# A change to a kernel

A Trainium2 kernel in raw Bass. Each change is traced through the code before it is run; then its result is given, and at the end why.

## The inputs

The reference program's inputs, by name, type and shape:

~~~text
L0_attn_x: float32 [1, 1024, 512]
L0_attn_wq_a: float32 [128, 512]
L0_attn_q_a_ln_w: float32 [128]
L0_attn_wq_b: float32 [4096, 128]
L0_attn_wkv_a: float32 [96, 512]
L0_attn_kv_a_ln_w: float32 [32]
L0_attn_wkv_b: float32 [6144, 32]
L0_attn_wo: float32 [512, 4096]
L0_ffn_gate_w: int32 [1376, 512]
L0_ffn_gate_s: float32 [1]
L0_ffn_up_w: int32 [1376, 512]
L0_ffn_up_s: float32 [1]
L0_ffn_down_w: int32 [512, 1376]
L0_ffn_down_s: float32 [1]
L0_c: float32 [1, 512]
L0_wmod: float32 [512, 3072]
~~~

## The kernel

This version passes the check below. Parts that the changes do not touch are left out, as marked.

~~~python
import concourse.bass as bass
from concourse import mybir
from concourse.alu_op_type import AluOpType as ALU
from contextlib import ExitStack
import math
import numpy as np
F32 = mybir.dt.float32
F32R = mybir.dt.float32r
BF16 = mybir.dt.bfloat16
I32 = mybir.dt.int32
ACT = mybir.ActivationFunctionType
AX = mybir.AxisListType
P = 128
S, D, H = 1024, 512, 32
R, L, HALF = 128, 32, 32
NOPE, VD = 64, 128
I = 1376
G, HG = 8, 4
KR = 2 * HALF + L
KD = D // P
NS = S // P
QB = 512
NQB = S // QB
# ... lines 24 to 27 left out
MASKED = -1e30
STEPS = [(qb, kt) for qb in range(NQB) for kt in range((qb + 1) * QB // P)]
# ... lines 30 to 36 stand in the diff
def maxima_parts():
    parts = []
    for qt in range(NS):
        for lo in range(0, (qt + 1) * P, 512):
# ... lines 41 to 47 stand in the diff
    return (NOPE + 2 * HALF) ** -0.5 * m * m
def width(s):
    qb, kt = STEPS[s]
    return min(QB, (qb + 1) * QB - kt * P)
def units_of(s):
    return width(s) // P
def first_tile(s):
    return (STEPS[s][0] + 1) * QB // P - units_of(s)
EXPS = [(s, i, min(2, units_of(s) - i)) for s in range(NSTEP) for i in range(0, units_of(s), 2)]
NEXP = len(EXPS)
# ... lines 58 to 63 stand in the diff
    def __init__(self, sem):
        self.c, self.small, self.rope, self.tables, self.wa = (
            sem("c_loaded"), sem("small_loaded"), sem("rope_loaded"), sem("tables_loaded"), sem("wa_loaded"))
        self.x = [sem("x_half0"), sem("x_half1")]
        self.wm = [sem(f"wmod{n}_loaded") for n in range(6)]
        self.w, self.xr, self.wv = sem("weights_loaded"), sem("x_reloaded"), sem("wv_loaded")
        self.wo = [sem("wo_even_loaded"), sem("wo_odd_loaded")]
        self.const, self.one, self.silu, self.scb = sem("constants"), sem("bias_row"), sem("silu_c"), sem("scb")
        self.m, self.mc = sem("mod_products"), sem("mod_copied")
        self.mv, self.sq, self.rs, self.xn = sem("moments"), sem("roots"), sem("rstd"), sem("x_normal")
        self.wah, self.wal = sem("wa_high"), sem("wa_low")
        self.tr, self.full, self.hi, self.lo = sem("h_turned"), sem("h_full"), sem("h_high"), sem("h_low")
        self.pj, self.ss, self.rt, self.inv = sem("projected"), sem("squares"), sem("rms_roots"), sem("rms_inverse")
# ... lines 77 to 89 stand in the diff
            sem("attn_high"), sem("attn_low"), sem("products"), sem("products_gated"), sem("residual"))
        self.mv2, self.sq2, self.rs2, self.xn2 = sem("moments2"), sem("roots2"), sem("rstd2"), sem("x_normal2")
        self.tr2, self.full2, self.hi2, self.lo2 = sem("h2_turned"), sem("h2_full"), sem("h2_high"), sem("h2_low")
        self.fw = [sem("ffn_even_loaded"), sem("ffn_odd_loaded")]
        self.fh, self.fl, self.fdh, self.fdl = sem("ffn_high"), sem("ffn_low"), sem("down_high"), sem("down_low")
        self.fg, self.fu, self.fsg, self.fhid = sem("gate"), sem("up"), sem("silu_gate"), sem("hidden")
        self.hh, self.hl = sem("hidden_high"), sem("hidden_low")
        self.y2, self.yr2, self.ot = sem("down"), sem("down_gated"), sem("out_tile")
        self.st = [sem("stored_even"), sem("stored_odd")]
class Memory:
    def __init__(self, nc):
        self.nc = nc
# ... lines 102 to 108 stand in the diff
        self.cT = take("cT", [P, KD])
        self.silu_c = take("silu_c", [P, KD])
# ... lines 111 to 120 stand in the diff
        rest = self.at
        self.KH = take("KH", [P, S], F32R)
        self.KL = take("KL", [P, S], F32R)
        self.V = take("V", [P, NS, L])
# ... lines 125 to 127 left out
        self.sin = take("sin", [P, S])
        self.cos = take("cos", [P, S])
        big = self.at
        self.PR = take("PR", [P, 3, HG, QB])
        self.RD = take("RD", [P, QB])
        self.inverse = take("inverse", [P, QB // L])
        self.RT = take("RT", [P, 4, 512])
        self.RE = take("RE", [P, 2, 512])
        self.WP = take("WP", [P, 2 * P])
        self.WN = take("WN", [NOPE, HG, R])
        self.WK = take("WK", [NOPE, HG, L])
# ... lines 139 to 149 stand in the diff
        self.WAL = take("WAL", [P, KD, ROWS], F32R)
        self.xn = take("xn", [P, 2, D])
# ... lines 152 to 161 left out
        self.key = take("key", [P, 2, KR])
        assert self.at <= rest
        self.at = late
        self.WI = take("WI", [P, 2, 2, KD, P], I32)
        self.DI = take("DI", [P, 2, D], I32)
        self.at = big
# ... lines 168 to 172 left out
        self.at = big
        self.DH = take("DH", [P, NCH, D], F32R)
        self.DL = take("DL", [P, NCH, D], F32R)
        self.at = rest
        self.Y2 = take("Y2", [P, 2, D])
        self.OT = take("OT", [P, 2, D])
# ... lines 179 to 193 stand in the diff
        self.HH, self.HL = [[self.hidden_part(hl, b) for b in range(2)] for hl in range(2)]
    def take(self, name, shape, dt=F32):
        size = 2 if dt == BF16 else 4
        for n in shape[1:]:
            size *= n
        offset = self.at
        self.at += (size + 31) // 32 * 32
# ... lines 201 to 207 stand in the diff
        return self.key[:, b].rearrange("p (n c) -> p c n", c=3)
    def slot(self, s):
        qb, kt = STEPS[s]
# ... lines 211 to 226 stand in the diff
        places += [(0.06 + 0.1 * m, ("fold", m), 1.3) for m in range(G)]
        places += [(0.3 + 0.3 * n, ("gate", n), 2.5) for n in range(2)]
    else:
        places += maxima_places()
# ... lines 231 to 261 stand in the diff
    places += [(place + 0.15, (name[0], name[1], "next"), 0) for place, name, _ in QUERY_PLACES]
    places += [(0.1 + 0.35 * n + 0.08 * k, ("modrow", n, k), 0) for n in range(2) for k in range(KD)]
    return [name for _, name, _ in sorted(places, key=lambda x: x[0])]
TABLES = [window_table(w) for w in range(G)]
PROLOGUE = prologue_table()
BANKED = ("w", "even", "odd", "lat", "part", "rows", "den", "fold")
def side_turns():
    order = [(name[0], 0) + name[1:] for _, name, _ in QUERY_PLACES]
# ... lines 270 to 280 stand in the diff
    kind = name[0]
    g = w + 2 if kind in ("w", "even", "odd", "lat", "split") else w + 1 if kind in ("part", "join", "rows") else w
    if kind in ("den", "inv", "norm") and name[1] == 1:
        g = w - 1
    return (kind, g) + name[1:]
TURN = side_turns()
DEN0 = {w: TURN[("den", w, 0)] for w in range(G)}
# ... lines 288 to 295 stand in the diff
        sp.dma_start(M.PR[:, n % 3], t["wmod"][MOD_ORDER[n]]).then_inc(S_.wm[n], 16)
    def load_weights(g):
        if g > 0:
            sp.wait_ge(S_.wl, g)
# ... lines 300 to 315 stand in the diff
            sp.wait_ge(S_.side, TURN[("fold", G - 1, m - 2)] + 1)
        sp.dma_start(M.WO[m % 2], t["wo"][m].rearrange("p (h d) -> p h d", h=HG)).then_inc(S_.wo[m % 2], 16)
# ... lines 318 to 325 left out
    for dst, name in ((M.lnq, "lnq"), (M.lnkv, "lnkv"), (M.ffn_s, "ffn_s")):
        sp.dma_start(dst[:], t[name]).then_inc(S_.small, 16)
    sp.dma_start(M.rope_k[:], t["rope_k"]).then_inc(S_.rope, 16)
    for n in (2, 3, 4):
        load_mod(n)
    sp.dma_start(M.cos[:], t["cos"]).then_inc(S_.tables, 16)
# ... lines 332 to 353 stand in the diff
    load_chunk(1)
    for ch in range(2, NCH):
        sp.wait_ge(S_.fl, ch - 1)
        sp.wait_ge(S_.fdl, ch - 1)
# ... lines 358 to 364 left out
def pe_program(nc, M, PS, S_):
# ... lines 366 to 378 left out
        ins = pe.matmul(PS[:, 3 + n, :], M.scb[:, k, :], M.PR[:, (4 + n) % 3, k, :], start=(k == 0), stop=(k == KD - 1))
# ... lines 380 to 389 left out
    def project_inputs(st):
# ... lines 391 to 396 left out
        for n, (h, w) in enumerate(((M.hH, M.WAH), (M.hL, M.WAH), (M.hH, M.WAL))):
            for k in range(KD):
                ins = pe.matmul(PS[:, 2 + b, 0:ROWS], h[:, b, k, :], w[:, k, :], start=(n == 0 and k == 0),
                                stop=(n == 2 and k == KD - 1))
        ins.then_inc(S_.pj, 1)
    def turn_latents(st):
# ... lines 403 to 405 left out
            pe.wait_ge(S_.ql, st - 1)
        pe.transpose(PS[:, 4 + b, 0:P], M.qn[:, b, :], M.ident[:])
# ... lines 408 to 414 stand in the diff
        pe.wait_ge(S_.w, 48 * (g + 1))
        for h in ((0, 1), (2,), (3,))[i]:
            ins = pe.matmul(bank[:, h * L:(h + 1) * L], M.WN[:, h, :], M.WK[:, h, :], start=True, stop=True)
        ins.then_inc(S_.side, 1)
    def project_queries(kind, g, hf):
        block = ("even", "odd", "lat").index(kind)
        cols = slice(hf * 512, hf * 512 + 512)
        bank = side_bank(TURN[(kind, g, hf)])
        pe.wait_ge(S_.wl, g + 1)
        for k, (w, q) in enumerate(((M.WH, M.QNH), (M.WL, M.QNH), (M.WH, M.QNL))):
            ins = pe.matmul(bank, w[:, block * P:(block + 1) * P], q[:, cols], start=(k == 0), stop=(k == 2))
        ins.then_inc(S_.side, 1)
    def maxima_part(g, k):
# ... lines 428 to 436 stand in the diff
            ins = pe.matmul(corner, M.identb[:], M.maskb[:].unsqueeze(1).broadcast_to([P, n, P]), start=False, stop=True)
        ins.then_inc(S_.side, 1)
# ... lines 439 to 451 stand in the diff
        pe.wait_ge(S_.wv, 16)
        pe.wait_ge(S_.wo[m % 2], 16 * (m // 2 + 1))
        for h in range(HG):
            ins = pe.matmul(bank[h * L:(h + 1) * L, :], M.WV[:, m, h, :], M.WO[m % 2][:, h, :], start=True, stop=True)
        ins.then_inc(S_.side, 1)
    def side(key):
        kind, g = key[0:2]
        if kind == "w":
            fold_nope(g, key[2])
        elif kind in ("even", "odd", "lat"):
            project_queries(kind, g, key[2])
        elif kind == "part":
            maxima_part(g, key[2])
        elif kind == "rows":
            maxima_rows(g)
        elif kind == "den":
            denominator(g, key[2])
        elif kind == "fold":
            fold_values(key[2])
    def scores(w, s, i):
        qb, kt = STEPS[s]
        e = FIRST_EXP[s] + i // 2
        turn = NEXP * w + e
        if i % 2 == 0 and turn >= 2:
            pe.wait_ge(S_.p, turn - 1)
# ... lines 477 to 490 stand in the diff
        qb, kt = STEPS[s]
        wd = width(s)
        pe.wait_ge(S_.p, NEXP * w + LAST_EXP[s] + 1)
        if kt == 0 and 2 * w + qb > 0:
            pe.wait_ge(S_.o, 2 * w + qb)
        for h in range(HG):
            ins = pe.matmul(PS[h * L:(h + 1) * L, 4, QB - wd:QB], M.V[:, kt, :], M.slot(s)[:, h, 0:wd],
                            start=(kt == 0), stop=(kt == blocks_of(qb) - 1))
        ins.then_inc(S_.pv, 1)
# ... lines 500 to 504 left out
    for st in range(NS + 3):
        if st < NS:
            turn_inputs(st)
        if 0 <= st - 1 < NS:
# ... lines 509 to 515 stand in the diff
    columns = [(n, d) for n in (2, 3) for d in range(KD)]
    for _, name, _ in QUERY_PLACES:
# ... lines 518 to 523 left out
    for name in PROLOGUE:
        if name[0] == "modrow":
            mod_rows(name[1], name[2])
        else:
# ... lines 528 to 548 stand in the diff
        pe.wait_ge(S_.al, st + 1)
        if st >= 2:
            pe.wait_ge(S_.yr, st - 1)
        for n, (a, w) in enumerate(((M.AH, M.MH), (M.AL, M.MH), (M.AH, M.ML))):
            for g in range(G):
                ins = pe.matmul(PS[:, b, :], a[:, b, g, :], w[:, g, :], start=(n == 0 and g == 0), stop=(n == 2 and g == G - 1))
        ins.then_inc(S_.y, 1)
    def turn_hidden(st):
        b = st % 2
        pe.wait_ge(S_.xn2, st + 1)
        if st >= 2:
            pe.wait_ge(S_.full2, st - 1)
# ... lines 561 to 567 stand in the diff
            turn_hidden(st - 1)
    def gate_up(ch):
# ... lines 570 to 573 left out
        for w, hf in ((0, 0), (1, 0), (0, 1), (1, 1)) if ch == 0 else ((0, 0), (0, 1), (1, 0), (1, 1)):
            if ch == 0 and w == 0:
                pe.wait_ge(S_.lo2, NS // 2 * (hf + 1))
            for n, (a, h) in enumerate(((M.FH, M.h2H), (M.FL, M.h2H), (M.FH, M.h2L))):
                for k in range(KD):
                    ins = pe.matmul(PS[0:m, 4 * b + 2 * w + hf, :], a[:, b, w, k, 0:m],
# ... lines 580 to 603 left out
def act_program(nc, t, M, PS, S_):
    act = nc.scalar
    xt = t["x"].rearrange("(n p) d -> p n d", p=P)
    for hf in range(2):
# ... lines 608 to 613 left out
    for hf in range(2):
# ... lines 615 to 631 left out
        bank = PS[:, 2 + b, :]
# ... lines 633 to 640 left out
    def latents_high(st):
        b = st % 2
        cols = slice(st * P, (st + 1) * P)
        bank = PS[:, 4 + b, :]
# ... lines 645 to 647 left out
    for st in range(NS + 3):
# ... lines 649 to 651 left out
            roots(st - 2)
        if 0 <= st - 3 < NS:
# ... lines 654 to 666 stand in the diff
        if key[0] == "w" and key[2] == 2:
            weights_high(key[1])
        elif key[0] == "split":
            split_high(key[1], key[2])
    def exponentials(w, e):
        s, i, n = EXPS[e]
        qb, kt = STEPS[s]
        turn = NEXP * w + e
        act.wait_ge(S_.sc, turn + 1)
        if i == 0 and kt == 0:
            if w > 0:
                act.wait_ge(S_.side, (DEN0, DEN1)[qb][w - 1] + 1)
        elif i == 0:
            j = ADDS.index(s)
            before = NSTEP * w + ADDS[j - 2] - (NSTEP if j < 2 else 0)
# ... lines 682 to 688 stand in the diff
    def empty(w, qb):
        act.wait_ge(S_.pv, NSTEP * w + (4 if qb == 0 else NSTEP))
        act.activation(M.out_of(w, qb), PS[:, 4, :], ACT.Copy).then_inc(S_.o, 1)
    for _, name, _ in QUERY_PLACES:
        side((name[0], 0) + name[1:])
    for name in PROLOGUE:
        if name[-1] == "next":
# ... lines 696 to 720 stand in the diff
            act.wait_ge(S_.y, st - 1)
        act.activation(M.AH[:, st % 2], M.attn[:, :, st * P:(st + 1) * P], ACT.Copy).then_inc(S_.ah, 1)
# ... lines 723 to 726 left out
    def modulate2(st):
# ... lines 728 to 731 left out
        for d in range(KD):
            ins = act.activation(M.full2[:, b, d, :], PS[:, 2 + b, d * P:(d + 1) * P], ACT.Identity,
                                 scale=M.mod_col[:, 2, d:d + 1], bias=M.mod_col[:, 3, d:d + 1])
# ... lines 735 to 741 stand in the diff
            attn_high(st + 1)
        if st > 0:
# ... lines 744 to 793 left out
def dve_program(nc, M, PS, S_):
    dve = nc.vector
    n_mv = 0
    for hf in range(2):
# ... lines 798 to 804 left out
        dve.reciprocal(M.rstd[:, half], M.rstd[:, half]).then_inc(S_.rs, 1)
    dve.wait_ge(S_.small, 48)
# ... lines 807 to 813 stand in the diff
        dve.wait_ge(S_.m, n + 1)
        dve.tensor_scalar(M.mod_col[:, n, :], dst, 1.0 if n % 2 == 0 else 0.0, None, ALU.add).then_inc(S_.mc, 1)
# ... lines 816 to 836 left out
        bank = PS[:, 2 + b, :]
# ... lines 838 to 853 left out
        cols = slice(st * P, (st + 1) * P)
        bank = PS[:, 4 + b, :]
# ... lines 856 to 869 left out
    def weights_folded(g, i):
        turn = TURN[("w", g, i)]
        h0, h1 = ((0, 2), (2, 3), (3, 4))[i]
        if i == 0:
            dve.wait_ge(S_.w, 48 * (g + 1))
            if g > 0:
                dve.wait_ge(S_.wl, g)
# ... lines 877 to 883 stand in the diff
        half = 2 * g + hf
        dve.wait_ge(S_.side, turn + 1)
# ... lines 886 to 900 stand in the diff
            dve.tensor_tensor(M.RE[:, 1, :], M.RT[:, 2, :], M.RT[:, 3, :], ALU.add).then_inc(S_.re, 1)
# ... lines 902 to 946 stand in the diff
                      M.inverse[:].unsqueeze(2).broadcast_to([P, QB // L, L])).then_inc(S_.rd, 1)
    def fold_copied(m):
        turn = TURN[("fold", G - 1, m)]
        dve.wait_ge(S_.side, turn + 1)
        if m == 0:
            dve.wait_ge(S_.sc, NEXP * (G - 1))
# ... lines 953 to 959 stand in the diff
        dve.scalar_tensor_tensor(out=size, in0=gate[:], scalar=-1.0, in1=gate[:], op0=ALU.mult, op1=ALU.max).then_inc(S_.gt, 1)
        dve.tensor_scalar(twice, gate[:], 0.0, 2.0, ALU.is_ge, ALU.mult).then_inc(S_.gt, 1)
# ... lines 962 to 966 left out
    def side(key):
        kind, g = key[0:2]
        if kind == "w":
            weights_folded(g, key[2])
        elif kind == "even":
            even(g, key[2])
        elif kind == "odd":
            odd(g, key[2])
        elif kind == "lat":
            latent(g, key[2])
        elif kind == "split" and g == 0:
            split_low_first(key[2])
        elif kind == "part":
            part_reduced(g, key[2])
        elif kind == "join":
            join(g)
        elif kind == "rows":
            rows_copied(g)
        elif kind == "den":
            sums_copied(g, key[2])
        elif kind == "inv":
            invert(g, key[2])
        elif kind == "fold":
            fold_copied(key[2])
        elif kind == "gate":
            floor_gate(key[2])
    def add(w, s):
        qb, kt = STEPS[s]
        wd = width(s)
        j = ADDS.index(s)
        dve.wait_ge(S_.p, NEXP * w + LAST_EXP[s] + 1)
# ... lines 998 to 1006 stand in the diff
        side((name[0], 0) + name[1:])
        if len(columns) > 4:
            n, d = columns.pop(0)
# ... lines 1010 to 1012 left out
    for name in PROLOGUE:
        if name[0] == "modrow":
            if name[2] == KD - 1:
                gate_copied(name[1])
# ... lines 1017 to 1037 stand in the diff
                          ALU.subtract).then_inc(S_.al, 1)
    def gated(st):
# ... lines 1040 to 1124 left out
def pool_program(nc, M, S_):
# ... lines 1126 to 1142 left out
    pool.memset(M.identb[:], 0.0).then_inc(S_.mask, 1)
    pool.memset(M.maskb[:], 0.0).then_inc(S_.mask, 1)
    pool.wait_ge(S_.mask, 2)
    pool.affine_select(out=M.identb[:], in_=M.identb[:], compare_op=ALU.not_equal, fill=1.0, base=0,
# ... lines 1147 to 1164 stand in the diff
    def normalise(w, qb):
        pool.wait_ge(S_.o, 2 * w + qb + 1)
        pool.wait_ge(S_.rd, 2 * (2 * w + qb + 1))
        pool.tensor_tensor(M.out_of(w, qb), M.out_of(w, qb), M.RD[:], ALU.mult).then_inc(S_.no, 1)
    def side(key):
        kind, g = key[0:2]
        if kind == "w" and key[2] == 2:
            weights_low(g)
        elif kind == "odd" and g > 0:
            rotate(g, key[2])
        elif kind == "split" and g > 0:
# ... lines 1176 to 1213 stand in the diff
        pool.wait_ge(S_.yr, st + 1)
        pool.tensor_tensor(M.x1[:, st, :], M.x1[:, st, :], M.Y[:, st % 2], ALU.add).then_inc(S_.yg, 1)
        if st > 0:
            pool.wait_ge(S_.hi2, st)
            cols = slice((st - 1) * P, st * P)
# ... lines 1219 to 1221 left out
    cols = slice((NS - 1) * P, NS * P)
# ... lines 1223 to 1230 left out
def build(nc, t, out):
    with ExitStack() as top:
        S_ = Signals(lambda name: top.enter_context(nc.semaphore(name)))
        PS = top.enter_context(nc.psum_tensor("PS", [P, 8, 512], F32))
        M = Memory(nc)
# ... lines 1236 to 1248 left out
    keep = 1.0 - ramp
    extra = 1.0 / base ** (np.arange(0, dim, 2, dtype=np.float32) / dim)
    inv = extra / factor * (1.0 - keep) + extra * keep
# ... lines 1252 to 1272 left out
        "cos": np.tile(cosT, (4, 1)),
        "sin": np.tile(sinT, (4, 1)),
# ... lines 1275 to 1295 left out
~~~

## The check

Each version is built for the chip and then run in the instruction-level simulator with its race detector on. The run must end, and the outputs must be finite and agree with the reference within bounds. A version can fail by a data race, a semaphore race, a deadlock, NaN or inf, wrong values, a read of memory that it has not written, or a refusal by the build. The simulator fills memory that was never written with NaN and refuses most reads of bytes that still belong to an earlier tile. The race detector takes semaphore waits and drains, with what follows from them, as order. Queue order serves between TensorE's matmuls and transposes, except in the row-tile case below; on another engine it does not order a compute instruction's write after an earlier compute instruction's read, whatever the distance. It also counts as data races, when nothing orders them, two engines on one PSUM bank and 32-partition quadrant, reads included; two matmuls from different row tiles of one tiling mode into one bank and quadrant; and two Pool instructions in which different Q7 cores both read or both write the same 16 partitions, the cores being counted from each operand's start partition. A wait on an engine's compute instruction covers its earlier compute instructions. Most reads of SBUF or PSUM bytes last written under another tensor's name are refused, padding included.

## Change 1, to the kernel above

~~~diff
--- before.py
+++ after.py
@@ -30,7 +30,6 @@
 NSTEP = len(STEPS)
 ADDS = [s for s in range(NSTEP) if STEPS[s][1] > 0]
 NADD = len(ADDS)
-POOL_HEADS = 2
 ROWS = R + KR + 2 * HALF
 KV = R + 2 * HALF
 MOD_ORDER = [1, 0, 4, 3, 2, 5]
@@ -41,7 +40,7 @@
             w = min(512, (qt + 1) * P - lo)
             n = 512 // w
             parts += [(qt, lo, w, h, n) for h in range(0, HG, n)]
-    return sorted(parts, key=lambda part: part[3] + part[4])
+    return sorted(parts, key=lambda part: (part[0] >= NS // 2, part[3] + part[4]))
 PARTS = maxima_parts()
 def softmax_scale():
     m = 0.1 * math.log(128.0) + 1.0
@@ -58,6 +57,15 @@
 FIRST_EXP = [min(e for e in range(NEXP) if EXPS[e][0] == s) for s in range(NSTEP)]
 LAST_EXP = [max(e for e in range(NEXP) if EXPS[e][0] == s) for s in range(NSTEP)]
 DIAGONALS = [s for s in range(NSTEP) if first_tile(s) == STEPS[s][1]]
+UNITS = [(s, i) for s in range(NSTEP) for i in range(units_of(s))]
+NUNIT = len(UNITS)
+VALUE_LAG, ADD_LAG = 3, 2
+def due(n, lag):
+    return [((n - lag) // NUNIT * -1, s) for s in range(NSTEP) if UNITS.index((s, units_of(s) - 1)) == (n - lag) % NUNIT]
+VALUES = [due(n, VALUE_LAG) for n in range(NUNIT)]
+SUMS = [due(n, ADD_LAG) for n in range(NUNIT)]
+LATE_VALUES = [s for n in range(NUNIT) for ago, s in VALUES[n] if ago]
+LATE_SUMS = [s for n in range(NUNIT) for ago, s in SUMS[n] if ago]
 def blocks_of(qb):
     return (qb + 1) * QB // P
 class Signals:
@@ -77,13 +85,13 @@
         self.cr, self.kr, self.t2 = sem("latents_read"), sem("key_made"), sem("latents_turned")
         self.qh, self.ql = sem("latents_high"), sem("latents_low")
         self.wf, self.wh, self.wl = sem("w_folded"), sem("w_high"), sem("w_low")
-        self.side, self.free = sem("side_filled"), sem("side_free")
+        self.side, self.free = sem("side_filled"), [sem(f"side_bank{b}_free") for b in range(3)]
         self.re, self.th, self.lh, self.tl = sem("rotated"), sem("rot_high"), sem("latent_high"), sem("rot_low")
-        self.q = [sem(f"q_sent{h}") for h in range(HG)]
+        self.q = [[sem(f"q_half{hf}_sent{h}") for h in range(HG)] for hf in range(2)]
         self.nm, self.nd = sem("maxima_joined"), sem("maxima_sent")
         self.mask = sem("masks")
         self.sc, self.p, self.pv = sem("scores"), sem("weights"), sem("values")
-        self.ad, self.ae = sem("pool_added"), sem("dve_added")
+        self.ad = sem("added")
         self.o, self.rd, self.no = sem("values_copied"), sem("sums_inverted"), sem("values_normal")
         self.mh, self.gt = sem("fold_high"), sem("gate_floor")
         self.ah, self.al, self.y, self.yr, self.yg = (
@@ -102,7 +110,7 @@
         self.at = 16512
         take = self.take
         self.ident = take("ident", [P, P])
-        self.ones = take("ones", [P, P])
+        self.ones = take("ones", [P, L])
         self.gate_a = take("gate_a", [P, D])
         self.gate_b = take("gate_b", [P, D])
         self.lnq = take("lnq", [P, 1])
@@ -111,10 +119,14 @@
         self.ffn_s = take("ffn_s", [P, 3])
         self.mod_col = take("mod_col", [P, 4, KD])
         self.eps = take("eps", [P, 2])
+        moments = self.at
+        self.NMa = take("NMa", [P, 2, HG, NS // 2])
+        self.NMb = take("NMb", [P, HG, NS // 2])
+        self.at = moments
         self.stats = take("stats", [P, NS, 6])
         self.mv = take("mv", [P, NS, 2])
         self.rstd = take("rstd", [P, NS])
-        self.Q = take("Q", [P, 2, 2, HG, S], F32R)
+        self.Q = take("Q", [P, 2, 2, NQB, HG, QB], F32R)
         self.TQ = take("TQ", [P, 3, 2, S], F32R)
         wide = self.at
         self.wide = take("wide", [P, NC, S])
@@ -139,11 +151,11 @@
         self.WF = take("WF", [P, 3 * P])
         self.WH = take("WH", [P, 3 * P], F32R)
         self.WL = take("WL", [P, 3 * P], F32R)
-        self.NMa = take("NMa", [P, HG, NS])
-        self.NMb = take("NMb", [P, HG, NS // 2])
         self.NM = take("NM", [HG * NS, P], F32R)
         self.identb = take("identb", [P, P], BF16)
         self.maskb = take("maskb", [P, P], BF16)
+        self.mask = take("mask", [P, P], F32R)
+        self.identr = take("identr", [P, P], F32R)
         self.at = wide
         self.WA = take("WA", [P, KD, ROWS])
         self.WAH = take("WAH", [P, KD, ROWS], F32R)
@@ -179,15 +191,16 @@
         assert self.at <= late
         self.x1 = self.TQ[:, 0:2].bitcast(F32).rearrange("p b l (n d) -> p (b l n) d", d=D)
         self.wo_slot = self.TQ[:, 2].bitcast(F32)
-        self.MH = self.Q[:, 0, 0].rearrange("p h (n d) -> p (h n) d", d=D)
-        self.ML = self.Q[:, 0, 1].rearrange("p h (n d) -> p (h n) d", d=D)
-        self.h2H, self.h2L = self.Q[:, 1, 0], self.Q[:, 1, 1]
+        self.MH = self.Q[:, 0, 0].rearrange("p f h q -> p (f h) q")
+        self.ML = self.Q[:, 0, 1].rearrange("p f h q -> p (f h) q")
+        self.h2H, self.h2L = [self.Q[:, 1, hl].rearrange("p f h q -> p (f h q)").rearrange("p (k s) -> p k s", s=S)
+                              for hl in range(2)]
         self.attn = self.wide[:, 0:G, :]
         self.SUM = [self.wide[:, G:G + 2, :].rearrange("p c (h q) -> p (c h) q", q=QB), self.PR[:, 2]]
         self.scb = self.RD[:].rearrange("p (k n) -> p k n", k=KD)
         self.WO = [self.RT[:], self.wo_slot.rearrange("p l (n d) -> p (l n) d", d=D)]
         self.WV = self.RE[:].rearrange("p a (g h l) -> p (a g) h l", h=HG, l=L)
-        self.FH, self.FL = [self.Q[:, 0, hl].rearrange("p h s -> p (h s)")
+        self.FH, self.FL = [self.Q[:, 0, hl].rearrange("p f h q -> p (f h q)")
                             .rearrange("p (b w k m) -> p b w k m", b=2, w=2, k=KD) for hl in range(2)]
         self.SG = self.wo_slot[:, 0, :]
         self.hid_rest = self.wo_slot[:, 1, :]
@@ -201,7 +214,7 @@
         assert self.at <= 229344, name
         return self.nc.alloc_sbuf_tensor_at(name, shape, dt, offset=offset)
     def hidden_part(self, hl, b):
-        whole = self.Q[:, b, hl].rearrange("p h s -> p (h s)")
+        whole = self.Q[:, b, hl].rearrange("p f h q -> p (f h q)")
         lo = whole.shape[1] // 2 if b == 0 else 0
         return whole[:, lo:lo + NCH * P].rearrange("p (c n) -> p c n", n=P)
     def key_parts(self, b):
@@ -211,16 +224,16 @@
         return self.SUM[qb] if kt == 0 else self.PR[:, ADDS.index(s) % 2]
     def out_of(self, g, qb):
         return self.attn[:, g, qb * QB:(qb + 1) * QB]
-QUERY_PLACES = [(0.13, ("w", 0), 0.5), (0.14, ("w", 1), 0.15), (0.15, ("w", 2), 0.15), (0.25, ("even", 0), 1.2),
-                (0.28, ("odd", 0), 1.2), (0.36, ("lat", 0), 1.3), (0.40, ("split", 0), 0.0),
-                (0.54, ("even", 1), 1.2), (0.57, ("odd", 1), 1.2), (0.65, ("lat", 1), 1.3), (0.75, ("split", 1), 0.0)]
-WINDOW_US = 56.0
+QUERY_PLACES = [(0.10, ("w", 0), 0.5), (0.105, ("w", 1), 0.15), (0.11, ("w", 2), 0.15), (0.26, ("even", 0), 1.2),
+                (0.29, ("odd", 0), 1.2), (0.34, ("lat", 0), 1.3), (0.38, ("split", 0), 0.0),
+                (0.47, ("even", 1), 1.2), (0.50, ("odd", 1), 1.2), (0.55, ("lat", 1), 1.3), (0.60, ("split", 1), 0.0)]
+WINDOW_US = 57.0
 SLACK = 0.04
 def maxima_places():
     cost = [0.14 + w * n / 960 for _, _, w, _, n in PARTS]
-    begin, end = 0.1, 0.80
+    begin, end = 0.04, 0.78
     places = [(begin + (end - begin) * sum(cost[:k]) / sum(cost), ("part", k), cost[k]) for k in range(len(PARTS))]
-    return places + [(end + 0.01, ("join",), 0.1), (end + 0.02, ("rows",), 0.3)]
+    return places + [(end + 0.02, ("join",), 0.1), (end + 0.07, ("rows",), 0.3)]
 def window_table(w):
     places = []
     if w == G - 1:
@@ -231,31 +244,22 @@
         if w < G - 2:
             places += QUERY_PLACES
     if w > 0:
-        places += [(0.09, ("den", 1), 0.7), (0.10, ("inv", 1), 0.8), (0.17, ("norm", 1), 0.0)]
-    total = sum(width(s) for s in range(NSTEP))
-    table = {}
-    place = free = 0.0
-    for s in range(NSTEP + 1):
-        spots = [(("s", s, i), 3 * P / 4, None) for i in range(units_of(s))] if s < NSTEP else []
-        if s > 0:
-            if s == NSTEP:
-                spots.append(("last", 0, 1))
-            spots.append((("v", s - 1), width(s - 1) / 8, None))
-        if s == NSTEP:
-            spots.append(("end", 0, 0))
-        for spot, cost, keep in spots:
-            if spot[0] == "v" and s - 1 in ADDS:
-                free = max(free, place) + ((HG - POOL_HEADS) * width(s - 1) / 850 + 0.07) / WINDOW_US
-            place += cost / total
-            places.sort(key=lambda x: x[0])
-            names = table.setdefault(spot, [])
-            while places and (len(places) > keep if keep is not None else max(places[0][0], free - SLACK) <= place):
-                _, name, busy = places.pop(0)
-                names.append(name)
-                free = max(free, place) + busy / WINDOW_US
-        if s == 4:
-            places.append((place + 0.04, ("den", 0), 0.7))
-            places += [(place + 0.05, ("inv", 0), 0.8), (place + 0.12, ("norm", 0), 0.0)]
+        places += [(0.15, ("den", 1), 0.7), (0.16, ("inv", 1), 0.8), (0.24, ("norm", 1), 0.0)]
+    places += [(0.42, ("den", 0), 0.7), (0.43, ("inv", 0), 0.8), (0.50, ("norm", 0), 0.0)]
+    places.sort(key=lambda x: x[0])
+    table = []
+    free = 0.0
+    for n in range(NUNIT):
+        place = (n + 1) / NUNIT
+        for ago, s in SUMS[n]:
+            if s in ADDS:
+                free = max(free, place) + (HG * width(s) / 960 + 0.07) / WINDOW_US
+        names = []
+        while places and (n == NUNIT - 1 or max(places[0][0], free - SLACK) <= place):
+            _, name, busy = places.pop(0)
+            names.append(name)
+            free = max(free, place) + busy / WINDOW_US
+        table.append(names)
     return table
 def prologue_table():
     places = [(place, name, 0) for place, name, _ in maxima_places()]
@@ -270,11 +274,8 @@
     for name in PROLOGUE:
         order.append((name[0], 1, name[1]) if name[-1] == "next" else (name[0], 0) + name[1:])
     for w in range(G):
-        for s in range(NSTEP + 1):
-            units = [("s", s, i) for i in range(units_of(s))] if s < NSTEP else ["last"]
-            for spot in units + [("v", s - 1)]:
-                order += [of_window(w, name) for name in TABLES[w].get(spot, [])]
-        order += [of_window(w, name) for name in TABLES[w]["end"]]
+        for names in TABLES[w]:
+            order += [of_window(w, name) for name in names]
     order.append(("den", G - 1, 1))
     return {key: n for n, key in enumerate(key for key in order if key[0] in BANKED)}
 def of_window(w, name):
@@ -288,8 +289,12 @@
 DEN1 = {w: TURN[("den", w, 1)] for w in range(G)}
 def bank_of(turn):
     return 5 + turn % 3
+def freed(key):
+    return TURN[key] // 3 + 1
 def sp_program(nc, t, out, M, S_):
     sp = nc.sync
+    def wait_free(engine, key):
+        engine.wait_ge(S_.free[TURN[key] % 3], freed(key))
     def load_mod(n):
         if n >= 3:
             sp.wait_ge(S_.m, n - 2)
@@ -300,16 +305,17 @@
         sp.dma_start(M.WP[:], t["wq_pe"][g]).then_inc(S_.w, 16)
         sp.dma_start(M.WN[:].rearrange("p h r -> p (h r)"), t["wq_nope"][g]).then_inc(S_.w, 16)
         sp.dma_start(M.WK[:].rearrange("p h r -> p (h r)"), t["wk"][g]).then_inc(S_.w, 16)
-    def send_queries(g):
-        sp.wait_ge(S_.tl, 2 * (g + 1))
+    def send_queries(g, hf):
+        cols = slice(hf * QB, hf * QB + QB)
+        sp.wait_ge(S_.tl, 2 * g + hf + 1)
         if g > 1:
-            sp.wait_ge(S_.sc, NEXP * (g - 1))
+            sp.wait_ge(S_.sc, NEXP * (g - 2) + (FIRST_EXP[4] if hf == 0 else NEXP))
         for h in range(HG):
-            sp.dma_start(M.Q[0:KR, g % 2, :, h, :].bitcast(F32),
-                         M.TQ[h * L:(h + 1) * L].bitcast(F32)).then_inc(S_.q[h], 16)
+            sp.dma_start(M.Q[0:KR, g % 2, :, hf, h, :].bitcast(F32),
+                         M.TQ[h * L:(h + 1) * L, :, :, cols].bitcast(F32)).then_inc(S_.q[hf][h], 16)
     def send_maxima(g):
-        sp.wait_ge(S_.free, TURN[("rows", g)] + 1)
-        sp.dma_start(M.Q[KR:KR + 1, g % 2, 0, :, :].rearrange("p h (n q) -> p (h n) q", q=P).bitcast(F32),
+        wait_free(sp, ("rows", g))
+        sp.dma_start(M.Q[KR:KR + 1, g % 2, 0].rearrange("p f h (n q) -> p (f h n) q", q=P).bitcast(F32),
                      M.NM[:].bitcast(F32)).then_inc(S_.nd, 16)
     def load_wo(m):
         if m >= 2:
@@ -332,22 +338,29 @@
     sp.dma_start(M.sin[:], t["sin"]).then_inc(S_.tables, 16)
     load_weights(0)
     sp.wait_ge(S_.one, 1)
-    send_queries(0)
+    send_queries(0, 0)
+    send_queries(0, 1)
     load_weights(1)
     load_mod(5)
+    send_queries(1, 0)
     send_maxima(0)
-    for w in range(G - 1):
+    for w in range(G):
         if w < G - 2:
             load_weights(w + 2)
-        send_queries(w + 1)
+        if w < G - 1:
+            send_queries(w + 1, 1)
+        if w < G - 2:
+            send_queries(w + 2, 0)
         if w == G - 2:
-            for h in range(HG):
-                sp.wait_ge(S_.q[h], 16 * G)
+            for hf in range(2):
+                for h in range(HG):
+                    sp.wait_ge(S_.q[hf][h], 16 * G)
             sp.dma_start(M.x1, t["x"].rearrange("(n p) d -> p n d", p=P)).then_inc(S_.xr, 16)
             sp.dma_start(M.RE[:].rearrange("p a b -> p (a b)"), t["wv"]).then_inc(S_.wv, 16)
             load_wo(0)
             load_wo(1)
-        send_maxima(w + 1)
+        if w < G - 1:
+            send_maxima(w + 1)
     for m in range(2, G):
         load_wo(m)
     load_chunk(0)
@@ -408,7 +421,7 @@
         pe.transpose(PS[0:KR, 4 + b, P:2 * P], M.key[:, b, :], M.ident[:]).then_inc(S_.t2, 1)
     def side_bank(turn):
         if turn >= 3:
-            pe.wait_ge(S_.free, turn - 2)
+            pe.wait_ge(S_.free[turn % 3], turn // 3)
         return PS[:, bank_of(turn), :]
     def fold_nope(g, i):
         bank = side_bank(TURN[("w", g, i)])
@@ -428,9 +441,10 @@
         qt, lo, w, h0, n = PARTS[k]
         bank = side_bank(TURN[("part", g, k)])
         diagonal = (qt + 1) * P == lo + w
+        qs = slice(qt % 4 * P, qt % 4 * P + P)
         for i in range(n):
-            pe.wait_ge(S_.q[h0 + i], 16 * (g + 1))
-            ins = pe.matmul(bank[:, i * w:(i + 1) * w], M.Q[0:KR, g % 2, 0, h0 + i, qt * P:(qt + 1) * P],
+            pe.wait_ge(S_.q[qt // 4][h0 + i], 16 * (g + 1))
+            ins = pe.matmul(bank[:, i * w:(i + 1) * w], M.Q[0:KR, g % 2, 0, qt // 4, h0 + i, qs],
                             M.KH[0:KR, lo:lo + w], start=(i == 0), stop=(i == n - 1 and not diagonal))
         if diagonal:
             corner = bank[:, 0:n * w].rearrange("p (h k) -> p h k", k=w)[:, :, w - P:]
@@ -439,13 +453,12 @@
     def maxima_rows(g):
         bank = side_bank(TURN[("rows", g)])
         pe.wait_ge(S_.nm, g + 1)
-        pe.transpose(bank[0:HG * NS, 0:P], M.NMa[:].rearrange("p h n -> p (h n)"), M.ident[:]).then_inc(S_.side, 1)
+        pe.transpose(bank[0:HG * NS, 0:P], M.NMa[:].rearrange("p f h n -> p (f h n)"), M.ident[:]).then_inc(S_.side, 1)
     def denominator(w, qb):
         bank = side_bank((DEN0, DEN1)[qb][w])
         pe.wait_ge(S_.ad, NADD * w + (3 if qb == 0 else NADD))
-        pe.wait_ge(S_.ae, NADD * w + (3 if qb == 0 else NADD))
         for h in range(HG):
-            ins = pe.matmul(bank[h * L:(h + 1) * L, :], M.ones[:, 0:L], M.SUM[qb][:, h, :], start=True, stop=True)
+            ins = pe.matmul(bank[h * L:(h + 1) * L, :], M.ones[:], M.SUM[qb][:, h, :], start=True, stop=True)
         ins.then_inc(S_.side, 1)
     def fold_values(m):
         bank = side_bank(TURN[("fold", G - 1, m)])
@@ -477,14 +490,15 @@
         if s == 0 and i == 0:
             pe.wait_ge(S_.nd, 16 * (w + 1))
         ks = slice(kt * P, (kt + 1) * P)
-        qs = slice((first_tile(s) + i) * P, (first_tile(s) + i + 1) * P)
+        q0 = (first_tile(s) + i) * P - qb * QB
+        qs = slice(q0, q0 + P)
         dst = PS[:, 2 * (turn % 2) + i % 2, :]
-        pe.matmul(dst, M.KH[0:KR + 1, ks], M.Q[0:KR + 1, w % 2, 0, :, qs], start=True, stop=False)
-        pe.matmul(dst, M.KL[0:KR, ks], M.Q[0:KR, w % 2, 0, :, qs], start=False, stop=False)
         diagonal = i == 0 and s in DIAGONALS
-        ins = pe.matmul(dst, M.KH[0:KR, ks], M.Q[0:KR, w % 2, 1, :, qs], start=False, stop=not diagonal)
+        pe.matmul(dst, M.KH[0:KR + 1, ks], M.Q[0:KR + 1, w % 2, 0, qb, :, qs], start=True, stop=False)
+        pe.matmul(dst, M.KL[0:KR, ks], M.Q[0:KR, w % 2, 0, qb, :, qs], start=False, stop=False)
+        ins = pe.matmul(dst, M.KH[0:KR, ks], M.Q[0:KR, w % 2, 1, qb, :, qs], start=False, stop=not diagonal)
         if diagonal:
-            ins = pe.matmul(dst, M.maskb[:], M.identb[:].unsqueeze(1).broadcast_to([P, HG, P]), start=False, stop=True)
+            ins = pe.matmul(dst, M.mask[:], M.identr[:].unsqueeze(1).broadcast_to([P, HG, P]), start=False, stop=True)
         if i + 1 == EXPS[e][1] + EXPS[e][2]:
             ins.then_inc(S_.sc, 1)
     def values(w, s):
@@ -509,7 +523,7 @@
             project_inputs(st - 1)
         if 0 <= st - 3 < NS:
             turn_latents(st - 3)
-    pe.wait_ge(S_.mask, 4)
+    pe.wait_ge(S_.mask, 6)
     pe.wait_ge(S_.one, 1)
     pe.wait_ge(S_.ql, NS)
     pe.wait_ge(S_.scb, 1)
@@ -528,21 +542,15 @@
             side((name[0], 1, name[1]) if name[-1] == "next" else (name[0], 0) + name[1:])
     pe.wait_ge(S_.mc, 6)
     for w in range(G):
-        for s in range(NSTEP + 1):
-            if s < NSTEP:
-                for i in range(units_of(s)):
-                    scores(w, s, i)
-                    for name in TABLES[w].get(("s", s, i), []):
-                        side(of_window(w, name))
-            if s == NSTEP:
-                for name in TABLES[w]["last"]:
-                    side(of_window(w, name))
-            if s > 0:
-                values(w, s - 1)
-                for name in TABLES[w].get(("v", s - 1), []):
-                    side(of_window(w, name))
-        for name in TABLES[w]["end"]:
-            side(of_window(w, name))
+        for n, (s, i) in enumerate(UNITS):
+            scores(w, s, i)
+            for ago, before in VALUES[n]:
+                if ago <= w:
+                    values(w - ago, before)
+            for name in TABLES[w][n]:
+                side(of_window(w, name))
+    for s in LATE_VALUES:
+        values(G - 1, s)
     denominator(G - 1, 1)
     def products(st):
         b = st % 2
@@ -561,7 +569,8 @@
         for d in range(KD):
             ins = pe.transpose(PS[:, 2 + b, d * P:(d + 1) * P], M.xn2[:, b, d * P:(d + 1) * P], M.ident[:])
         ins.then_inc(S_.tr2, 1)
-    pe.wait_ge(S_.free, len(TURN))
+    for b in range(3):
+        pe.wait_ge(S_.free[b], (len(TURN) + 2 - b) // 3)
     for st in range(NS):
         products(st)
         if st > 0:
@@ -654,13 +663,14 @@
             latents_high(st - 3)
     def weights_high(g):
         act.wait_ge(S_.wf, g + 1)
-        act.wait_ge(S_.free, TURN[("w", g, 2)] + 1)
+        for i in range(3):
+            act.wait_ge(S_.free[TURN[("w", g, i)] % 3], freed(("w", g, i)))
         act.activation(M.WH[:], M.WF[:], ACT.Copy).then_inc(S_.wh, 1)
     def split_high(g, hf):
         cols = slice(hf * 512, hf * 512 + 512)
-        if hf == 0 and g > 0:
+        if g > 0:
             for h in range(HG):
-                act.wait_ge(S_.q[h], 16 * g)
+                act.wait_ge(S_.q[hf][h], 16 * g)
         act.wait_ge(S_.re, 2 * (2 * g + hf) + 2)
         act.activation(M.TQ[:, 0:2, 0, cols], M.RE[:], ACT.Copy).then_inc(S_.th, 1)
     def side(key):
@@ -682,7 +692,6 @@
             if before > 0:
                 act.wait_ge(S_.pv, before + 1)
                 act.wait_ge(S_.ad, NADD * w + j - 1)
-                act.wait_ge(S_.ae, NADD * w + j - 1)
         banks = PS[:, 2 * (turn % 2):2 * (turn % 2) + n, :].rearrange("p u (h q) -> p u h q", q=P)
         tiles = M.slot(s)[:, :, i * P:(i + n) * P].rearrange("p h (u q) -> p u h q", q=P)
         act.activation(tiles, banks, ACT.Exp).then_inc(S_.p, 1)
@@ -696,25 +705,16 @@
             side((name[0], 1, name[1]))
     act.wait_ge(S_.mc, 6)
     for w in range(G):
-        for s in range(NSTEP + 1):
-            if s < NSTEP:
-                for i in range(units_of(s)):
-                    e = FIRST_EXP[s] + i // 2
-                    if i + 1 == EXPS[e][1] + EXPS[e][2]:
-                        exponentials(w, e)
-                    for name in TABLES[w].get(("s", s, i), []):
-                        side(of_window(w, name))
-            if s == NSTEP:
-                for name in TABLES[w]["last"]:
-                    side(of_window(w, name))
-            if s > 0:
-                for name in TABLES[w].get(("v", s - 1), []):
-                    side(of_window(w, name))
-            if s == 4:
-                empty(w, 0)
-        for name in TABLES[w]["end"]:
-            side(of_window(w, name))
-        empty(w, 1)
+        for n, (s, i) in enumerate(UNITS):
+            e = FIRST_EXP[s] + i // 2
+            if i + 1 == EXPS[e][1] + EXPS[e][2]:
+                exponentials(w, e)
+            for ago, before in VALUES[n]:
+                if ago <= w and before in (3, NSTEP - 1):
+                    empty(w - ago, STEPS[before][0])
+            for name in TABLES[w][n]:
+                side(of_window(w, name))
+    empty(G - 1, 1)
     def attn_high(st):
         act.wait_ge(S_.no, 2 * (G - 1) + st * P // QB + 1)
         if st >= 2:
@@ -735,7 +735,6 @@
         ins.then_inc(S_.full2, 1)
     act.wait_ge(S_.pv, NSTEP * G)
     act.wait_ge(S_.ad, NADD * G)
-    act.wait_ge(S_.ae, NADD * G)
     attn_high(0)
     for st in range(NS):
         if st < NS - 1:
@@ -807,7 +806,8 @@
     dve.wait_ge(S_.const, 5)
     dve.wait_ge(S_.silu, 1)
     for k in range(KD):
-        ins = dve.tensor_scalar(M.scb[:, k, :], M.ones[:], M.silu_c[:, k:k + 1], None, ALU.mult)
+        ins = dve.tensor_scalar(M.scb[:, k, :].rearrange("p (n l) -> p n l", l=L),
+                                M.ones[:].unsqueeze(1).broadcast_to([P, P // L, L]), M.silu_c[:, k:k + 1], None, ALU.mult)
     ins.then_inc(S_.scb, 1)
     dve.tensor_scalar(M.lnq[:], M.lnq[:], softmax_scale(), None, ALU.mult)
     def mod_copied(n, dst):
@@ -877,7 +877,7 @@
             dve.tensor_scalar(M.WF[:, 0:2 * P], M.WP[:], M.lnq[:], None, ALU.mult).then_inc(S_.wf, 1)
         dve.wait_ge(S_.side, turn + 1)
         dve.tensor_scalar(M.WF[:, 2 * P + h0 * L:2 * P + h1 * L], PS[:, bank_of(turn), h0 * L:h1 * L], M.lnq[:], None,
-                          ALU.mult).then_inc(S_.free, 1)
+                          ALU.mult).then_inc(S_.free[turn % 3], 1)
     def even(g, hf):
         turn = TURN[("even", g, hf)]
         cols = slice(hf * 512, hf * 512 + 512)
@@ -886,15 +886,15 @@
         if half > 0:
             dve.wait_ge(S_.re, 2 * half)
         dve.tensor_tensor(M.RT[:, 0, :], PS[:, bank_of(turn), :], M.cos[:, cols], ALU.mult)
-        dve.tensor_tensor(M.RT[:, 3, :], PS[:, bank_of(turn), :], M.sin[:, cols], ALU.mult).then_inc(S_.free, 1)
+        dve.tensor_tensor(M.RT[:, 3, :], PS[:, bank_of(turn), :], M.sin[:, cols], ALU.mult).then_inc(S_.free[turn % 3], 1)
     def odd(g, hf):
         turn = TURN[("odd", g, hf)]
         cols = slice(hf * 512, hf * 512 + 512)
         dve.wait_ge(S_.side, turn + 1)
         dve.tensor_tensor(M.RT[:, 1, :], PS[:, bank_of(turn), :], M.sin[:, cols], ALU.mult)
-        dve.tensor_tensor(M.RT[:, 2, :], PS[:, bank_of(turn), :], M.cos[:, cols], ALU.mult).then_inc(S_.free, 1)
+        dve.tensor_tensor(M.RT[:, 2, :], PS[:, bank_of(turn), :], M.cos[:, cols], ALU.mult).then_inc(S_.free[turn % 3], 1)
         if g == 0:
-            dve.wait_ge(S_.free, turn + 1)
+            dve.wait_ge(S_.free[turn % 3], freed(("odd", g, hf)))
             if hf == 1:
                 dve.wait_ge(S_.tl, 1)
             dve.tensor_tensor(M.RE[:, 0, :], M.RT[:, 0, :], M.RT[:, 1, :], ALU.subtract).then_inc(S_.re, 1)
@@ -902,45 +902,46 @@
     def latent(g, hf):
         turn = TURN[("lat", g, hf)]
         cols = slice(hf * 512, hf * 512 + 512)
-        if hf == 0 and g > 0:
+        if g > 0:
             for h in range(HG):
-                dve.wait_ge(S_.q[h], 16 * g)
+                dve.wait_ge(S_.q[hf][h], 16 * g)
         dve.wait_ge(S_.side, turn + 1)
         dve.tensor_copy(M.TQ[:, 2, 0, cols], PS[:, bank_of(turn), :]).then_inc(S_.lh, 1)
         dve.wait_ge(S_.lh, 2 * g + hf + 1)
         dve.tensor_tensor(M.TQ[:, 2, 1, cols], PS[:, bank_of(turn), :], M.TQ[:, 2, 0, cols].bitcast(F32),
-                          ALU.subtract).then_inc(S_.free, 1)
+                          ALU.subtract).then_inc(S_.free[turn % 3], 1)
     def split_low_first(hf):
         cols = slice(hf * 512, hf * 512 + 512)
-        dve.wait_ge(S_.free, TURN[("lat", 0, hf)] + 1)
+        dve.wait_ge(S_.free[TURN[("lat", 0, hf)] % 3], freed(("lat", 0, hf)))
         dve.wait_ge(S_.th, hf + 1)
         dve.tensor_tensor(M.TQ[:, 0:2, 1, cols], M.RE[:], M.TQ[:, 0:2, 0, cols].bitcast(F32),
                           ALU.subtract).then_inc(S_.tl, 1)
     def part_reduced(g, k):
         qt, lo, w, h0, n = PARTS[k]
         turn = TURN[("part", g, k)]
-        dst = M.NMb[:, h0:h0 + n, qt - NS // 2] if lo > 0 else M.NMa[:, h0:h0 + n, qt]
+        dst = M.NMb[:, h0:h0 + n, qt % 4] if lo > 0 else M.NMa[:, qt // 4, h0:h0 + n, qt % 4]
         dve.wait_ge(S_.side, turn + 1)
         dve.tensor_reduce(dst, PS[:, bank_of(turn), 0:n * w].rearrange("p (h k) -> p h k", k=w), axis=AX.X, op=ALU.max,
-                          negate=True).then_inc(S_.free, 1)
+                          negate=True).then_inc(S_.free[turn % 3], 1)
     def join(g):
-        dve.wait_ge(S_.free, TURN[("part", g, len(PARTS) - 1)] + 1)
-        dve.tensor_tensor(M.NMa[:, :, NS // 2:], M.NMa[:, :, NS // 2:], M.NMb[:], ALU.min).then_inc(S_.nm, 1)
+        for k in (len(PARTS) - 3, len(PARTS) - 2, len(PARTS) - 1):
+            dve.wait_ge(S_.free[TURN[("part", g, k)] % 3], freed(("part", g, k)))
+        dve.tensor_tensor(M.NMa[:, 1], M.NMa[:, 1], M.NMb[:], ALU.min).then_inc(S_.nm, 1)
     def rows_copied(g):
         turn = TURN[("rows", g)]
         dve.wait_ge(S_.side, turn + 1)
         if g > 0:
             dve.wait_ge(S_.nd, 16 * g)
-        dve.tensor_copy(M.NM[:], PS[0:HG * NS, bank_of(turn), 0:P]).then_inc(S_.free, 1)
+        dve.tensor_copy(M.NM[:], PS[0:HG * NS, bank_of(turn), 0:P]).then_inc(S_.free[turn % 3], 1)
     def sums_copied(w, qb):
         turn = (DEN0, DEN1)[qb][w]
         dve.wait_ge(S_.side, turn + 1)
         if 2 * w + qb > 0:
             dve.wait_ge(S_.no, 2 * w + qb)
-        dve.transpose(M.RD[:], PS[:, bank_of(turn), :]).then_inc(S_.free, 1)
+        dve.transpose(M.RD[:], PS[:, bank_of(turn), :]).then_inc(S_.free[turn % 3], 1)
     def invert(w, qb):
         half = 2 * w + qb
-        dve.wait_ge(S_.free, (DEN0, DEN1)[qb][w] + 1)
+        dve.wait_ge(S_.free[(DEN0, DEN1)[qb][w] % 3], freed(("den", w, qb)))
         dve.reciprocal(M.inverse[:], M.RD[:].rearrange("p (n l) -> p n l", l=L)[:, :, 0]).then_inc(S_.rd, 1)
         dve.wait_ge(S_.rd, 2 * half + 1)
         dve.transpose(M.RD[:].rearrange("p (n l) -> p n l", l=L),
@@ -953,7 +954,7 @@
         dve.tensor_copy(M.MH[:, m, :], PS[:, bank_of(turn), :]).then_inc(S_.mh, 1)
         dve.wait_ge(S_.mh, m + 1)
         dve.tensor_tensor(M.ML[:, m, :], PS[:, bank_of(turn), :], M.MH[:, m, :].bitcast(F32),
-                          ALU.subtract).then_inc(S_.free, 1)
+                          ALU.subtract).then_inc(S_.free[turn % 3], 1)
     def floor_gate(n):
         gate = (M.gate_a, M.gate_b)[n]
         size, twice = M.cos[:, 0:D], M.cos[:, D:2 * D]
@@ -998,9 +999,9 @@
         if kt == 1:
             dve.wait_ge(S_.pv, NSTEP * w + s)
         if NADD * w + j > 0:
-            dve.wait_ge(S_.ae, NADD * w + j)
-        sums = M.SUM[qb][:, POOL_HEADS:, QB - wd:QB]
-        dve.tensor_tensor(sums, sums, M.slot(s)[:, POOL_HEADS:, 0:wd], ALU.add).then_inc(S_.ae, 1)
+            dve.wait_ge(S_.ad, NADD * w + j)
+        sums = M.SUM[qb][:, :, QB - wd:QB]
+        dve.tensor_tensor(sums, sums, M.slot(s)[:, :, 0:wd], ALU.add).then_inc(S_.ad, 1)
     dve.wait_ge(S_.tables, 32)
     columns = [(n, d) for n in (2, 3) for d in range(KD)]
     for _, name, _ in QUERY_PLACES:
@@ -1017,21 +1018,14 @@
         else:
             side((name[0], 1, name[1]) if name[-1] == "next" else (name[0], 0) + name[1:])
     for w in range(G):
-        for s in range(NSTEP + 1):
-            if s < NSTEP:
-                for i in range(units_of(s)):
-                    for name in TABLES[w].get(("s", s, i), []):
-                        side(of_window(w, name))
-            if s == NSTEP:
-                for name in TABLES[w]["last"]:
-                    side(of_window(w, name))
-            if s > 0:
-                if s - 1 in ADDS:
-                    add(w, s - 1)
-                for name in TABLES[w].get(("v", s - 1), []):
-                    side(of_window(w, name))
-        for name in TABLES[w]["end"]:
-            side(of_window(w, name))
+        for n in range(NUNIT):
+            for ago, s in SUMS[n]:
+                if ago <= w and s in ADDS:
+                    add(w - ago, s)
+            for name in TABLES[w][n]:
+                side(of_window(w, name))
+    for s in LATE_SUMS:
+        add(G - 1, s)
     def attn_low(st):
         dve.wait_ge(S_.ah, st + 1)
         dve.tensor_tensor(M.AL[:, st % 2], M.attn[:, :, st * P:(st + 1) * P], M.AH[:, st % 2].bitcast(F32),
@@ -1147,18 +1141,22 @@
                        pattern=[[-1, P]], channel_multiplier=1).then_inc(S_.mask, 1)
     pool.affine_select(out=M.maskb[:], in_=M.maskb[:], compare_op=ALU.is_ge, fill=MASKED, base=0,
                        pattern=[[-1, P]], channel_multiplier=1).then_inc(S_.mask, 1)
+    pool.wait_ge(S_.mask, 4)
+    pool.tensor_copy(M.mask[:], M.maskb[:]).then_inc(S_.mask, 1)
+    pool.tensor_copy(M.identr[:], M.ident[:]).then_inc(S_.mask, 1)
     def weights_low(g):
         pool.wait_ge(S_.wh, g + 1)
         pool.tensor_tensor(M.WL[:], M.WF[:], M.WH[:].bitcast(F32), ALU.subtract).then_inc(S_.wl, 1)
     def rotate(g, hf):
         half = 2 * g + hf
-        pool.wait_ge(S_.free, TURN[("odd", g, hf)] + 1)
+        for kind in ("even", "odd"):
+            pool.wait_ge(S_.free[TURN[(kind, g, hf)] % 3], freed((kind, g, hf)))
         pool.wait_ge(S_.tl, half)
         pool.tensor_tensor(M.RE[:, 0, :], M.RT[:, 0, :], M.RT[:, 1, :], ALU.subtract).then_inc(S_.re, 1)
         pool.tensor_tensor(M.RE[:, 1, :], M.RT[:, 2, :], M.RT[:, 3, :], ALU.add).then_inc(S_.re, 1)
     def split_low(g, hf):
         cols = slice(hf * 512, hf * 512 + 512)
-        pool.wait_ge(S_.free, TURN[("lat", g, hf)] + 1)
+        pool.wait_ge(S_.free[TURN[("lat", g, hf)] % 3], freed(("lat", g, hf)))
         pool.wait_ge(S_.th, 2 * g + hf + 1)
         pool.tensor_tensor(M.TQ[:, 0:2, 1, cols], M.RE[:], M.TQ[:, 0:2, 0, cols].bitcast(F32),
                            ALU.subtract).then_inc(S_.tl, 1)
@@ -1176,38 +1174,15 @@
             split_low(g, key[2])
         elif kind == "norm":
             normalise(g, key[2])
-    def add(w, s):
-        qb, kt = STEPS[s]
-        wd = width(s)
-        j = ADDS.index(s)
-        pool.wait_ge(S_.p, NEXP * w + LAST_EXP[s] + 1)
-        if kt == 1:
-            pool.wait_ge(S_.pv, NSTEP * w + s)
-        if NADD * w + j > 0:
-            pool.wait_ge(S_.ad, NADD * w + j)
-        sums = M.SUM[qb][:, 0:POOL_HEADS, QB - wd:QB]
-        pool.tensor_tensor(sums, sums, M.slot(s)[:, 0:POOL_HEADS, 0:wd], ALU.add).then_inc(S_.ad, 1)
     for _, name, _ in QUERY_PLACES:
         side((name[0], 0) + name[1:])
     for name in PROLOGUE:
         if name[-1] == "next":
             side((name[0], 1, name[1]))
     for w in range(G):
-        for s in range(NSTEP + 1):
-            if s < NSTEP:
-                for i in range(units_of(s)):
-                    for name in TABLES[w].get(("s", s, i), []):
-                        side(of_window(w, name))
-            if s == NSTEP:
-                for name in TABLES[w]["last"]:
-                    side(of_window(w, name))
-            if s > 0:
-                if s - 1 in ADDS:
-                    add(w, s - 1)
-                for name in TABLES[w].get(("v", s - 1), []):
-                    side(of_window(w, name))
-        for name in TABLES[w]["end"]:
-            side(of_window(w, name))
+        for n in range(NUNIT):
+            for name in TABLES[w][n]:
+                side(of_window(w, name))
     normalise(G - 1, 1)
     pool.wait_ge(S_.xr, 16)
     for st in range(NS):
~~~

### Trace

1. Hunks in order.
- `POOL_HEADS` removed; `PARTS` sorted with query half first.
- `UNITS`, `due`, `VALUES`, `SUMS`, `LATE_*` added.
- `free` becomes three semaphores, `q` becomes 2×4, `ae` removed.
- `ones` shrinks to [P, 32]; `NMa`, `NMb` move onto `stats`/`mv`/`rstd`; `Q` gains a half axis; `mask`, `identr` (F32R) added; views of `Q` rewritten.
- Places, tables and turn order rebuilt per unit.
- SP: `send_queries(g, hf)`, `wait_free`, new loop.
- PE: `free[turn % 3]`, new `Q` indices, F32R mask matmul, `mask` wait 6, lagged values.
- ACT, DVE, Pool: new loops and waits; DVE adds all heads; Pool `add` removed; two Pool copies added.

2. Counts. `STEPS` has 4 + 8 = 12 steps, units 4,3,2,1,4,4,4,4,4,3,2,1, so NUNIT = 36. Last units sit at 3,6,8,9,13,17,21,25,29,32,34,35. EXPS per step are 2,2,1,1,2,2,2,2,2,2,1,1: NEXP = 20, `FIRST_EXP[4]` = 6. ADDS = [1,2,3,5,…,11], NADD = 10.

3. `due`. For n = 0, lag 3: −3//36 × −1 = 1, index 33, no step. n = 1 gives step 10 and n = 2 step 11, both with ago = 1. For lag 2: n = 0 gives step 10, n = 1 step 11. Both late lists are [10, 11], both in ADDS. Values land at n = 6, 9, 11, 12, 16, …, 35 and adds at 8, 10, 11, 19, …, 34. Each semaphore counts in step order.

4. Aliased memory. `NMa` is 2·4·4·4 = 128 bytes and `NMb` 64, together 192. `stats` is 8·6·4 = 192 bytes, so both lie inside `stats`. Are they read before being written under their own name? `part_reduced` writes every (qt, h) with lo = 0 into `NMa`, and every qt ≥ 4 with lo = 512 into `NMb`. `join` waits for the last three parts, covering all earlier DVE work. Is the first write ordered after the last read of `stats`? DVE's wait on `S_.side` follows PE's `wait_ge(S_.ql, NS)`, which lies downstream of the moments. Later use of `stats` by the second norm is in lines left out.

5. Space. `ones` saves 384 bytes. Moving `NMa`/`NMb` saves 192 later, and `mask` plus `identr` add 1024: net +448. The total against 229344 cannot be formed, since `NC` and lines 125–127 are left out.

6. `free` arithmetic. Turn t is the (t//3 + 1)-th release of bank t%3, matching `freed`. `side_bank` waits for turn//3, the release of turn − 3. The final wait `(len(TURN) + 2 - b) // 3` is the number of turns on bank b. All releases come from DVE in turn order, so each value has one source.

7. Pool copies. `pool.wait_ge(S_.mask, 4)` orders the copy after both selects. `M.identr` reads `M.ident`, whose writer stands in lines 1126–1142, left out. Output dtype F32R on Pool also occurs in `M.WL`, through `tensor_tensor`; the Trainium skill does not say whether `tensor_copy` differs. PE waits for 6 before use. The mask matmul has both operands F32R, 4 × 128 = 512 columns, `start=False` after the `start=True` score matmul.

8. Score banks. Unit n = 2 is turn 1, banks 2,3; PE at turn t waits `S_.p` ≥ t − 1, the exponential that last read that pair. At window 1, n = 0, ACT's `exponentials(1, 0)` waits `DEN0[0] + 1`, issued in window 0. For step 4 (exponential at n = 11) it waits `DEN1[w-1]`, placed at 0.15, nominally n = 5. Could DVE load push it past n = 11? Running `free` in µs/57: adds at n = 0, 1 bring it to about 0.066. Parts cost about 0.012 each, w 0.014, den 0.012, inv 0.014. By place 0.17 `free` stays near 0.2, so den 1 leaves by n = 6 or 7. PE's next wait on that exponential comes later than that.

9. Slots. The slot is `PR[j % 2]`. `exponentials(1, ·)` for step 1 (j = 0, n = 5): before = 12 + ADDS[−2] − 12 = 10, waits `pv` ≥ 11 and `ad` ≥ 9, that is step 10 of window 0, issued at n = 1 and n = 0. Step 2 (n = 8) waits `pv` ≥ 12, `ad` ≥ 10, issued at n = 2 and 1. Step 3 (n = 9, j = 2) needs values(1), issued at n = 9 after the score, and add(1) at n = 8. Step 5 (exponential at n = 15) needs values(2) at 11. Step 11 (n = 35) needs values(9), issued at n = 35 right after its score; values(9) needs only the exponential of n = 32. In window 0, steps 1 and 2 give before = −2, −1 and skip. No cycle forms.

10. `SUM`. `add` for kt = 1 waits `pv` ≥ 12w + s: step 1 at n = 8 needs values(0) from n = 6; step 5 at n = 19 needs values(4) from n = 16. Overwriting `SUM[qb]` waits for the previous denominator, which PE queues after the values that read it. `denominator(w, 0)` at 0.42 (n ≥ 15) needs three adds, done at n = 11. With Pool's `add` gone, its waits on `p`, `pv`, `ad` go; `normalise` keeps `o` and `rd`.

11. Bank 4. `empty(w, 0)` at n = 12 waits `pv` ≥ 12w + 4; values(4) at n = 16 waits `o` ≥ 2w + 1. `empty(w−1, 1)` at n = 2 precedes values(0) at n = 6, which waits `o` ≥ 2w. ACT's queue has each empty before any instruction needing the later values.

12. SP sends. Order: (0,0), (0,1), (1,0), maxima 0, then per window (w+1, 1), (w+2, 0), maxima w+1. `send_queries(1, 0)` needs `tl` ≥ 3, from the prologue's "next" split; maxima 0 is first needed at window 0. `send_queries(w+1, 1)` needs split(w+1, 1), made in window w − 1, and `sc` ≥ 20w. It overwrites `Q[(w+1)%2]` half 1, last read by scores of window w − 1. `send_queries(w+2, 0)` waits `sc` ≥ 20w + 6, all half-0 scores of window w. Parts for g = w + 1 take half 0 first, sent a window earlier. Does split(w+2, 1) deadlock? It waits `q[1]` ≥ 16(w+2), send (w+1, 1), issued earlier and needing nothing of window w beyond `load_weights(w+2)`, which waits `wl` ≥ w + 2 from window w − 1.

13. DMA semaphores. The next increment of `q[hf][h]` needs `tl` from a split that waited for the previous full count, and for half 0 `sc` values after the parts' waits. For half 1, the increment stays ordered after the previous DMA's completion through the split, so each multiple of 16 has one source.

14. Maxima row. `send_maxima(g)` writes row 96 of `Q[g%2]`, last read in window g − 2; it follows rows(g) in window g − 1. The order (f h n) matches `NMa` "p (f h n)" and qt = 4f + n. `TQ` halves are disjoint columns; `x1` waits for all eight `q` semaphores at 128. `MH` is overwritten after `sc` ≥ 140, end of window 6. `h2H` is still [P, 4, 1024]. `scb` gets 4 × 32 broadcast ones, the same values.

15. Tail. ACT's `empty(7, 1)` waits `pv` ≥ 96, given by the late values; `denominator(7, 1)` waits `ad` ≥ 80, given by the late sums.

16. Weighing. No printed line shows a fault. Open points are the space total (+448 bytes) and later use of `stats`, both in lines left out. The riskiest new access is the half-0 overwrite of `Q` during window w, closed by `sp.wait_ge(S_.sc, NEXP * (g - 2) + FIRST_EXP[4])`. The version is expected to pass.

Verdict before the run: it passes the check (chance of passing: 62 in 100).

### Result

The version passed the check.

## Why change 1 passed

A near version read memory that it had not written, or went out of bounds:

~~~text
RuntimeError: Attempt to read data for sbuf tensor identr_49 (id: 6) accessed memory that's potentially conflicting with
  - ident_50 (line 213, 
~~~

From that version to this one:

~~~diff
--- before.py
+++ after.py
@@ -110,5 +110,4 @@
         self.at = 16512
         take = self.take
-        self.identr = nc.alloc_sbuf_tensor_at("identr", [P, P], F32R, offset=self.at)
         self.ident = take("ident", [P, P])
         self.ones = take("ones", [P, L])
@@ -121,4 +120,8 @@
         self.mod_col = take("mod_col", [P, 4, KD])
         self.eps = take("eps", [P, 2])
+        moments = self.at
+        self.NMa = take("NMa", [P, 2, HG, NS // 2])
+        self.NMb = take("NMb", [P, HG, NS // 2])
+        self.at = moments
         self.stats = take("stats", [P, NS, 6])
         self.mv = take("mv", [P, NS, 2])
@@ -149,10 +152,9 @@
         self.WH = take("WH", [P, 3 * P], F32R)
         self.WL = take("WL", [P, 3 * P], F32R)
-        self.NMa = take("NMa", [P, 2, HG, NS // 2])
-        self.NMb = take("NMb", [P, HG, NS // 2])
         self.NM = take("NM", [HG * NS, P], F32R)
         self.identb = take("identb", [P, P], BF16)
         self.maskb = take("maskb", [P, P], BF16)
         self.mask = take("mask", [P, P], F32R)
+        self.identr = take("identr", [P, P], F32R)
         self.at = wide
         self.WA = take("WA", [P, KD, ROWS])
@@ -522,5 +524,5 @@
         if 0 <= st - 3 < NS:
             turn_latents(st - 3)
-    pe.wait_ge(S_.mask, 5)
+    pe.wait_ge(S_.mask, 6)
     pe.wait_ge(S_.one, 1)
     pe.wait_ge(S_.ql, NS)
@@ -1142,4 +1144,5 @@
     pool.wait_ge(S_.mask, 4)
     pool.tensor_copy(M.mask[:], M.maskb[:]).then_inc(S_.mask, 1)
+    pool.tensor_copy(M.identr[:], M.ident[:]).then_inc(S_.mask, 1)
     def weights_low(g):
         pool.wait_ge(S_.wh, g + 1)
~~~

The weakest place was the new mask matmul in `scores`, which reads `M.mask` and `M.identr` as F32R. The check states the rule, and the message shows it applied: most reads of bytes last written under another tensor's name are refused. The near version placed `identr` with `alloc_sbuf_tensor_at("identr", ..., offset=self.at)` without advancing `self.at`, so it shared its 512 bytes per partition with `ident`. No shown line writes under the name `identr`. The message names that pair, `identr_49` against `ident_50`; the reader is likely the mask matmul, the only printed read of `M.identr`.

This version gives `identr` its own bytes through `take("identr", [P, P], F32R)` and fills them with `pool.tensor_copy(M.identr[:], M.ident[:]).then_inc(S_.mask, 1)`. `S_.mask` counts two memsets, two selects and two copies, so `pe.wait_ge(S_.mask, 6)` covers both copies; the near version had one copy and waited for 5. The kernel before the change had no `identr`: it used `identb`, written under its own name and covered by a wait for 4.

The other new alias, `NMa`/`NMb` on `stats`, holds because `part_reduced` writes every element under those names before `join` and `maxima_rows` read them. Whether the near version's aliased read would harm a chip is not run, and the simulator pass settles nothing about the chip.

The trace in hindsight. The forecast was right. Step 7 decided it: Pool writes `identr` under its own name and PE waits for 6. Step 8 is false in "At window 1, n = 0, ACT's `exponentials(1, 0)`": the call stands at n = 1, because `i + 1 == EXPS[e][1] + EXPS[e][2]` first holds at i = 1; the wait it names is right. Steps 10 and 12 hold on a recount. Step 16 ranked the half-0 `Q` overwrite riskiest, while the near version broke at `identr`. Steps 4, 5 and 7 rested on left-out lines; step 8 was an estimate. The pass settles the space total, and that the build takes the F32R `tensor_copy`; the Pool read of `M.ident` and later `stats` use it settles for the simulator only.

To carry over. When a change adds a tensor name, above all a second dtype view of an existing constant, find the instruction that writes those bytes under that name. Then recount the semaphore value that the first reader waits for.
